# A change to a kernel

A Trainium2 kernel in raw Bass. Each change is traced through the code before it is run; then its result is given, and at the end why.

## The inputs

From the reference program:

~~~python
kernel_name = 'mk_adaln_d1_jaxref_r4_bd0e4c'
~~~

The reference program's inputs, by name, type and shape:

~~~text
L0_attn_hidden_states: float32 [4, 1024, 256]
L0_attn_Wq: float32 [256, 256]
L0_attn_Wk: float32 [256, 256]
L0_attn_Wv: float32 [256, 256]
L0_attn_Wg: float32 [256, 256]
L0_attn_Wo: float32 [256, 256]
L0_attn_lepe_w: float32 [256, 1, 5]
L0_attn_lepe_b: float32 [256]
L0_ffn_router_weight: float32 [32, 256]
L0_ffn_e_score_bias: float32 [32]
L0_ffn_gate_up_proj: float32 [32, 256, 256]
L0_ffn_down_proj: float32 [32, 256, 128]
L0_ffn_shared_gate_w: float32 [256, 256]
L0_ffn_shared_up_w: float32 [256, 256]
L0_ffn_shared_down_w: float32 [256, 256]
L0_c: float32 [4, 256]
L0_wmod: float32 [256, 1536]
~~~

## The kernel

This version passes the check below. Parts that the changes do not touch are left out, as marked.

~~~python
from contextlib import ExitStack
import numpy as np
import concourse.bass as bass
from concourse import mybir
F32 = mybir.dt.float32
I32 = mybir.dt.int32
U32 = mybir.dt.uint32
ALU = mybir.AluOpType
ACT = mybir.ActivationFunctionType
AX_X = mybir.AxisListType.X
PE, DVE, ACTE, SP = mybir.EngineType.PE, mybir.EngineType.DVE, mybir.EngineType.Activation, mybir.EngineType.SP
P = 128
B, S, D = 4, 1024, 256
H, DK = 8, 32
HW = DK // 2
C = D // P
HC = H // C
VW = P + 2
TILES = S // P
# ... lines 20 to 25 stand in the diff
TAPS = 5
PAD = TAPS // 2
E, I, TOPK = 32, 128, 6
WCOLS = C * 2 * I + D
# ... lines 30 to 37 left out
REGION = T + P
BLOCKS = T * TOPK // P + E
OUT_ROWS = TOPK * T
BUF = 8
# ... lines 42 to 48 stand in the diff
UNROLL = LAPS * BUF
DUO = 2
DUOS = BLOCKS // DUO
# ... lines 52 to 55 left out
PART = TPH
PARTS = NT // PART
# ... lines 58 to 68 stand in the diff
UNIT_LOADS = FIRST_UNIT * LAPS
def adaln_block_kernel(nc, x, w_q, w_k, w_v, w_g, w_o, lepe_w, lepe_b, w_router, e_bias, w_experts,
                       w_sg, w_su, w_sd, c_t, w_mod, rope_dim, consts, rank_consts, out):
    ctx = ExitStack()
    with ctx:
# ... lines 74 to 77 left out
        def sem(name):
            return ctx.enter_context(nc.semaphore(name))
        rows = nc.dram_tensor("expert_rows", ((E + 1) * REGION, ROW), F32, kind="Internal").ap()
        h2_cols = nc.dram_tensor("h2_cols", (PARTS - 2, P, C, HALF), F32, kind="Internal").ap()
        outs = nc.dram_tensor("expert_outs", (OUT_ROWS, D), F32, kind="Internal").ap()
        gate_rows = nc.dram_tensor("gate_rows", (1, B, 2, D), F32, kind="Internal").ap()
        ps_narrow = psum("ps_narrow", [P, 2, 512])
        ps_wide = psum("ps_wide", [P, 2, 2, 512])
        ps_kv = psum("ps_kv", [P, C, 512])
        x2 = sb("x2", [P, NT, D])
        mod_row = sb("mod_row", [P, B, 2, D])
        cst = sb("cst", [P, 2 * P + HC])
        ident = cst[:, 0:P]
        kv_mask = cst[:, P:2 * P]
        den_mask = cst[:, 2 * P:2 * P + HC]
        rcst = sb("rcst", [P, 2 * P + E + TILES + BLOCKS + 1])
        before = rcst[:, 0:P]
# ... lines 95 to 111 left out
        at = [0]
        def take(*shape, overlay=None, rows_=P):
            n = int(np.prod(shape))
            o = at[0] if overlay is None else overlay
            if overlay is None:
                at[0] += n
            assert o + n <= ARENA, (o, n)
            v = arena[0:rows_, o:o + n]
            if len(shape) == 2:
                v = v.rearrange("p (a b) -> p a b", a=shape[0])
            if len(shape) == 3:
                v = v.rearrange("p (a b c) -> p a b c", a=shape[0], b=shape[1])
            return v
        wall = take(E, WCOLS)
# ... lines 126 to 132 stand in the diff
        wv = take(C, D)
        wg = take(C, D)
        rdim = take(2, S)
        vt = take(C, S + 2 * PAD)
# ... lines 137 to 149 left out
        num = take(HALVES, C, HALF)
        gates4 = take(2, D, overlay=num_at, rows_=B)
        signs4 = take(2, D, overlay=num_at + 2 * D, rows_=B)
        qt = take(C, S)
        gt = take(C, S)
        lepe_at = at[0]
        lepe = take(C, S)
# ... lines 157 to 165 stand in the diff
        at[0] = max(at[0], wall_end)
        wr = take(C, E)
        mod_col = take(4 * C, B)
        h2t_at = at[0]
        h2t = take(C, S)
# ... lines 171 to 177 stand in the diff
        wmod = take(C, MOD, overlay=h2t_at)
        assert C * MOD <= C * S + TILES * D
# ... lines 180 to 194 left out
        mask, planes, not_first = (take(TILES, E) for _ in range(3))
        slot8 = take(TILES, 8)
        tok = take(TILES)
# ... lines 198 to 200 left out
        routing_end, at[0] = at[0], routing_at
# ... lines 202 to 204 left out
        at[0] = max(at[0], routing_end, blocks_end + C * HALF)
# ... lines 206 to 212 left out
        at[0] = max(at[0], ring_at + 2 * C * HALF)
# ... lines 214 to 230 left out
        mid = ([late[0], late[2]] + [take(C, HALF, overlay=h2_at + i * C * HALF) for i in range(2)]
               + [tail_in[1], take(C, HALF, overlay=h2_at)])
        rope_rows = take(2, TILES, HW, overlay=rope_at)
        moments = take(TPH, 6, overlay=rope_at + 2 * TILES * HW)
# ... lines 235 to 241 stand in the diff
        s_x_first, s_x_rest = [sem(f"s_x_first_in{hf}") for hf in range(HALVES)], sem("s_x_rest_in")
# ... lines 243 to 248 left out
        s_h2p = {i: sem(f"s_h2_part_in{i}") for i in range(PARTS) if i not in (2, 3)}
        s_out = sem("s_out_written")
        s_cond, s_mod_sums = sem("s_condition_silu"), sem("s_modulation_summed")
        s_gates, s_gates_out = sem("s_gates_bounded"), sem("s_gates_stored")
        s_mod_row, s_bcol = sem("s_mod_rows"), sem("s_mod_columns")
# ... lines 254 to 264 left out
        s_qk, s_qkread, s_vt, s_g = sem("s_qk_rotated"), sem("s_qk_read"), sem("s_vt_copied"), sem("s_g_copied")
# ... lines 266 to 275 stand in the diff
        s_x2 = sem("s_x2_added")
# ... lines 277 to 282 left out
        s_mask, s_rank, s_taken, s_slot = sem("s_chosen"), sem("s_ranked"), sem("s_ranks_taken"), sem("s_slots")
# ... lines 284 to 296 left out
        s_wgu = sem("s_block_weights_copied")
# ... lines 298 to 303 stand in the diff
        block = ctx.enter_context(nc.Block())
# ... lines 305 to 334 left out
        def _(sp):
            for hf in range(HALVES):
                sp.dma_start(x2[:, hf * TPH:(hf + 1) * TPH, :], x_v[0][:, hf * TPH:(hf + 1) * TPH, :]).then_inc(s_x_first[hf], 16)
            for dst, src in MOD_LOADS:
                sp.dma_start(dst, src).then_inc(s_w_mod, 16)
            for dst, src in PROJ_LOADS:
                sp.dma_start(dst, src).then_inc(s_w_proj, 16)
            for dst, src in GATE_LOADS:
                sp.dma_start(dst, src).then_inc(s_w_gates, 16)
            for dst, src in LOADS:
                sp.dma_start(dst, src).then_inc(s_w, 16)
            for b in range(1, B):
                sp.dma_start(x2[:, b * TILES:(b + 1) * TILES, :], x_v[b]).then_inc(s_x_rest, 16)
# ... lines 348 to 382 left out
            def write_padding(e):
                first = nc.values_load(pad_at[0:1, e:e + 1], engines=(SP,), min_val=0, max_val=E * REGION - P,
# ... lines 385 to 403 left out
            for b in range(B - 1):
                sp.wait_ge(s_scat[b], 16 * TILES * TOPK)
# ... lines 406 to 420 left out
            sp.wait_ge(s_scat[B - 1], 16 * TILES * TOPK)
# ... lines 422 to 428 left out
            for g in range(HALFWAY + 1, HALFWAY + 1 + BUF):
# ... lines 430 to 433 left out
                if g - HALFWAY - 1 < EARLY_IN:
# ... lines 435 to 456 stand in the diff
            last_out = nc.gpsimd.to_reg(OUT_ROWS - 1)
            def scatter_row(b, n):
                t, k = n // TOPK, n % TOPK
# ... lines 460 to 465 left out
            def wait_rows(b):
                pool.wait_ge(s_slot, b + 2)
                pool.wait_ge(s_hrow, 1 + (b + 1) * PAIRS)
            def scatter_through_round(b):
# ... lines 470 to 490 left out
                pool.wait_ge(s_gp, r * HALVES + 2)
# ... lines 492 to 508 stand in the diff
                pool.wait_ge(s_wo, r * HALVES + 2)
                scatter_rows(b, 46, TILES * TOPK)
# ... lines 511 to 554 left out
            for j in range(BLOCKS):
# ... lines 556 to 561 left out
                if j % EVERY == EVERY - 1 and n < TILES * TOPK:
# ... lines 563 to 569 stand in the diff
            def shared_silu(i):
                act.wait_ge(s_sg, i + 1)
                nc.scalar.activation(mid[i], ps_wide[:, 0], ACT.Silu).then_inc(s_sgs, 1)
            def norm_sums(norm, b, dump):
# ... lines 574 to 576 left out
                for t in range(TILES):
                    if norm == 1 and t % TPH == 0:
                        act.wait_ge(s_x2, b * HALVES + t // TPH + 1)
# ... lines 580 to 589 left out
                for t in range(TILES):
                    last = nc.scalar.activation(dump[:, t:t + 1, :], x2[:, b * TILES + t:b * TILES + t + 1, :], ACT.Square,
                                                bias=neg_mean[:, t:t + 1], accum_out=squares[:, t:t + 1])
# ... lines 593 to 600 left out
            def scaled(to, b, at_norm, done):
                for t in range(TILES):
                    col = slice(at_norm * TILES + t, at_norm * TILES + t + 1)
                    last = nc.scalar.activation(to[:, t:t + 1, :], x2[:, b * TILES + t:b * TILES + t + 1, :], ACT.Identity,
                                                bias=shifts[:, col], scale=rs_y[:, col])
# ... lines 606 to 615 left out
            for t in range(TPH):
                last = nc.scalar.activation(lepe_rows[:, t:t + 1, :], x2[:, t:t + 1, :], ACT.Square,
                                            bias=neg_means[:, t:t + 1], accum_out=sq[:, t:t + 1])
# ... lines 619 to 627 left out
            def body(b, front, back, follows):
                def copy_h1(b, p):
                    act.wait_ge(s_tr, b * PAIRS + p + 1)
                    for c in range(C):
                        last = nc.scalar.activation(h1t[:, c, p * 2 * P:(p + 1) * 2 * P],
                                                    ps_narrow[:, p % 2, c * 2 * P:(c + 1) * 2 * P], ACT.Identity,
                                                    bias=mod_col[:, c, b:b + 1], scale=mod_col[:, C + c, b:b + 1])
                    last.then_inc(s_h1, 1)
                def copy_v(hf):
                    act.wait_ge(s_kvt, b * HALVES + hf + 1)
                    nc.scalar.copy(v_sb[:, hf * TPH:(hf + 1) * TPH, :, 0:P],
                                   ps_kv[:].rearrange("p a (t c n) -> p (a t) c n", c=C, n=P)).then_inc(s_kvc, 1)
# ... lines 640 to 645 left out
                def copy_g(hf, slot):
                    act.wait_ge(s_gp, b * HALVES + hf + 1)
                    nc.scalar.copy(gt[:, :, hf * HALF:(hf + 1) * HALF], ps_wide[:, slot]).then_inc(s_g, 1)
                def copy_g_narrow():
                    act.wait_ge(s_gp, HALVES)
                    nc.scalar.copy(gt[:, :, HALF:S], ps_narrow[:]).then_inc(s_g, 1)
                if b == 0:
# ... lines 653 to 656 left out
                    nc.scalar.copy(rope_rows.rearrange("p i t n -> p (i t n)"), ps_kv[:, 0, 0:2 * TILES * HW]).then_inc(s_rope, 1)
# ... lines 658 to 665 left out
                def copy_h2(p):
# ... lines 667 to 670 left out
                    for c in range(C):
                        last = nc.scalar.activation(h2t[:, c, p * 2 * P:(p + 1) * 2 * P],
                                                    ps_narrow[:, p % 2, c * 2 * P:(c + 1) * 2 * P], ACT.Identity,
                                                    bias=mod_col[:, 2 * C + c, a:a + 1], scale=mod_col[:, 3 * C + c, a:a + 1])
# ... lines 675 to 678 left out
                def copy_rows(p):
                    if p == 0 and a >= 2:
                        act.wait_ge(s_scat[a - 2], 16 * TILES * TOPK)
# ... lines 682 to 693 stand in the diff
                if front:
# ... lines 695 to 701 left out
                if back:
                    second_norm(a)
                    if front:
                        copy_v(1)
                    else:
                        shared_silu(1)
# ... lines 708 to 718 stand in the diff
                if front and back:
                    copy_g(1, 1)
                if front and not back:
# ... lines 722 to 746 stand in the diff
                    copy_rows(3)
                if follows:
# ... lines 749 to 755 stand in the diff
            rounds(act, body)
            for i in range(2, BEFORE):
                shared_silu(i)
            def copy_rows_of(p):
                act.wait_ge(s_xbt, p + 1)
                nc.scalar.copy(xbt[:, p % 2, :], ps_narrow[:, p % 2]).then_inc(s_xbc, 1)
            def silu(p):
                if p < 2:
                    act.wait_ge(s_gu, p + 1)
                else:
                    act.wait_ge(s_y, p - 1)
# ... lines 767 to 774 left out
            def unit_silu(n):
                act.wait_ge(s_ug, n + 1)
                nc.scalar.activation(unit_mid, ps_kv[:, 0].rearrange("p (c n) -> p c n", c=C), ACT.Silu).then_inc(s_us, 1)
            act.wait_ge(s_slot, B + 1)
# ... lines 779 to 784 left out
            for p in range(DUOS):
                if p + 2 < DUOS:
                    act.wait_ge(s_xbt, p + 3)
                    copy_weights(p + 2)
                    copy_rows_of(p + 2)
# ... lines 790 to 803 stand in the diff
            pe.wait_ge(s_w_mod, WAIT_MOD)
# ... lines 805 to 817 left out
            def second_columns():
                for m in range(2 * C):
                    for c in range(C):
                        first = 3 * D + m * P
# ... lines 822 to 882 left out
            def body(b, front, back, follows):
# ... lines 884 to 904 left out
                def turn_rows(p):
                    if p == 1:
                        pe.wait_ge(s_lgm, b)
                    elif p == 2:
                        pe.wait_ge(s_hrow, 1 + a * PAIRS + 2)
                    elif p == 3 and front:
                        pe.wait_ge(s_taken, b + 1)
                    for i in range(2):
                        tok = slice((2 * p + i) * P, (2 * p + i + 1) * P)
                        for c in range(C):
                            last = nc.tensor.transpose(row_bank(p)[:, i * D + c * P:i * D + (c + 1) * P],
                                                       h2t[:, c, tok], ident)
                    last.then_inc(s_rowt, 1)
                def project_rows(w, lhs, hf, slot, done):
                    for i in range(TPH):
                        for c in range(C):
                            first = (hf * TPH + i) * P
# ... lines 922 to 949 left out
                def rank():
                    pe.wait_ge(s_mask, b)
# ... lines 952 to 967 stand in the diff
                    if p == 1:
                        pe.wait_ge(s_taken, b + 1)
                        if first:
                            pe.wait_ge(s_bcol, 2)
                    if p >= 2:
                        pe.wait_ge(s_h1, (b + 1) * PAIRS + p - 1)
                    turn(xhat, s_xhat, s_tr, (b + 1) * PAIRS, p)
                first = b == 0
# ... lines 976 to 1050 left out
                if not front:
                    for p in range(PAIRS):
                        turn_rows(p)
                    shared_down(1)
                    rank()
                    shared_up(2)
# ... lines 1057 to 1062 stand in the diff
                                      start=(t == 0), stop=(t == TILES - 1))
                    last.then_inc(s_kv, 1)
                    if back:
                        turn_rows(0)
                        turn_rows(1)
                    else:
                        second_columns()
                    pe.wait_ge(s_kvm, b + 1)
# ... lines 1071 to 1104 stand in the diff
                        turn_next(1)
                        if back:
                            turn_next(2)
# ... lines 1108 to 1133 left out
            def gate_up(p):
                pe.wait_ge(s_xbc, p + 1)
                bank = gate_up_bank(p)
                for i in range(DUO):
                    for half in range(2):
                        for c in range(C):
                            first = c * 2 * I + half * I
# ... lines 1141 to 1211 left out
            def sum_planes(n):
                if n >= 2:
                    pe.wait_ge(s_read, n - 1)
                shares = TAIL[n] in LAST
                pe.wait_ge(s_fin_pe[n], 16 * len(BY_PE[n]))
                for a in range(2):
                    for k in BY_PE[n]:
                        last = mm(summed[n % 2][:, a], ident, fin[n % FIN][k][:, 2 * a:2 * a + 2, :],
                                  start=(k == BY_PE[n][0]), stop=(k == BY_PE[n][-1] and not shares))
                if shares:
                    last = shared_down_onto(TAIL[n], summed[n % 2])
                last.then_inc(s_acc, 1)
            def shared_gate_up(i):
# ... lines 1225 to 1235 stand in the diff
            v = nc.vector
            linked = [0]
            def link(ins):
                ins.then_inc(s_link, 1)
                linked[0] += 1
                dve.wait_ge(s_link, linked[0])
            def alone():
                v.memset(spare_v[:], 0.0)
            def inverse_roots(lo, hi):
                both = slice(lo * TILES, hi * TILES)
                var, y, tmp = rs_v[:, both], rs_y[:, both], rs_t[:, both]
                link(v.tensor_scalar(var, sq[:, both], 1.0 / D, EPS, ALU.mult, ALU.add))
                link(v.tensor_scalar(y.bitcast(I32), var.bitcast(I32), -0.5, RSQRT_SEED, ALU.mult, ALU.add))
                for _ in range(3):
                    link(v.tensor_tensor(tmp, y, y, ALU.mult))
# ... lines 1251 to 1257 stand in the diff
            v.memset(not_first[:, :, 0:1], 0.0)
            v.memset(score[:, :, E:E + 2], SENTINEL).then_inc(s_slot, 1)
            v.memset(vt[:, :, 0:PAD], 0.0).then_inc(s_taken, 1)
            v.memset(vt[:, :, PAD + S:PAD + S + PAD], 0.0)
# ... lines 1262 to 1281 left out
            v.tensor_scalar(mod_col[:, C:2 * C, :], ps_narrow[:, 0, C * B:2 * C * B].rearrange("p (m b) -> p m b", b=B),
                            1.0, None, ALU.add).then_inc(s_bcol, 1)
            def bound_gates():
# ... lines 1285 to 1289 left out
                v.scalar_tensor_tensor(gates4, signs4, -1.0, gates4, ALU.add, ALU.mult).then_inc(s_gates, 1)
            def second_columns():
# ... lines 1292 to 1294 left out
                v.tensor_scalar(mod_col[:, 3 * C:4 * C, :], sums[:, C:2 * C], 1.0, None, ALU.add).then_inc(s_bcol, 1)
            def gate_of(n):
                return mod_row[:, n * PART // TILES, 1:2, :].to_broadcast([P, PART, D])
            def shared_mid(i):
                dve.wait_ge(s_sgs, i + 1)
                dve.wait_ge(s_su, i + 1)
                v.tensor_tensor(mid[i], mid[i], ps_wide[:, 1], ALU.mult).then_inc(s_sm, 1)
            def shared_add(i):
                dve.wait_ge(s_sd, i + 1)
                by_tile = ps_kv[:].rearrange("p a (t d) -> p (a t) d", d=D)
                part = x2[:, ORDER[i] * PART:(ORDER[i] + 1) * PART, :]
                link(v.tensor_tensor(by_tile, by_tile, gate_of(ORDER[i]), ALU.mult))
                v.tensor_tensor(part, part, by_tile, ALU.add).then_inc(s_sx, 1)
            def body(b, front, back, follows):
                a = b - 1
                def rotate_rows(hf, slot, n):
                    tiles = slice(hf * TPH, (hf + 1) * TPH)
# ... lines 1312 to 1372 left out
                def take_ranks():
                    dve.wait_ge(s_rank, b)
                    v.tensor_tensor(comb, ps_narrow[:, 1, 0:TILES * E].rearrange("p (t e) -> p t e", e=E),
                                    base1[:, None, :].to_broadcast(wide), ALU.add).then_inc(s_taken, 1)
                    dve.wait_ge(s_taken, b + 1)
                    link(v.tensor_tensor(comb, comb, mask, ALU.mult))
                def slots():
                    if a >= 2:
                        dve.wait_ge(s_scat[a - 2], 16 * TILES * TOPK)
                    slot_i = slots_i[a % 2]
                    v.tensor_copy(seen[:, 0, :], seen[:, TILES, :])
                    for t in range(TILES):
                        last = v.max(slot8[:, t, :], comb[:, t, :])
                    link(last)
                    v.tensor_scalar(slot_i[:, :, 0:TOPK], slot8[:, :, 0:TOPK], -1.0, None, ALU.add)
                    link(v.tensor_tensor(comb, prob, mask, ALU.mult))
                    link(v.tensor_reduce(psm, comb, AX_X, ALU.add))
                def rows_of_slots():
# ... lines 1391 to 1399 left out
                    v.tensor_scalar(tok, tok, float(S), None, ALU.add).then_inc(s_slot, 1)
                def convolve(taps):
                    for j in taps:
                        for c in range(C):
                            last = v.scalar_tensor_tensor(lepe[:, c], vt[:, c, j:j + S], lw[:, c, j:j + 1], lepe[:, c],
                                                          ALU.mult, ALU.add)
                        if j < TAPS - 1:
                            link(last)
# ... lines 1408 to 1436 stand in the diff
                if first:
# ... lines 1438 to 1443 left out
                    v.tensor_scalar(pad_row[:, D:ROW].rearrange("p (e n) -> p e n", n=2).bitcast(U32)[:, :, 1],
                                    pad_no.to_broadcast([P, E]), float(OUT_ROWS - T), None, ALU.add).then_inc(s_pad_row, 1)
# ... lines 1446 to 1449 left out
                    convolve(range(1, 2))
                    rotate(1, 1, 3, False)
                    rotate(1, 0, 4, True)
                    mask_kv()
# ... lines 1454 to 1464 stand in the diff
                    dve.wait_ge(s_squares[1], b)
                    if follows:
# ... lines 1467 to 1470 left out
                    convolve(range(1, 2))
                    rotate(1, 1, 3, True)
                    rotate(1, 0, 4, False)
# ... lines 1474 to 1483 stand in the diff
                    dve.wait_ge(s_squares[1], b)
# ... lines 1485 to 1491 left out
                    shared_mid(2)
                    slots()
                    rows_of_slots()
                if front:
# ... lines 1496 to 1501 stand in the diff
                        count_blocks(0, ps_narrow[:, 1])
# ... lines 1503 to 1505 left out
            def count_blocks(late_half, ps):
                dve.wait_ge(s_cnt, late_half + 1)
                ei = ecol_i[:, 2 * late_half:2 * late_half + 2]
                if late_half:
                    v.tensor_scalar(put_f[:], block_no[0:1, 0:UNROLL], -1.0, float(FULL + UNROLL - 1), ALU.mult, ALU.add)
                    link(v.tensor_tensor(pad_f[:], ps[0:1, E:2 * E], base1[0:1, :], ALU.add))
                    v.tensor_scalar(pad_at[:], pad_f[:], -1.0, None, ALU.add).then_inc(s_table, 1)
                link(v.tensor_scalar(ei[:, 0:1], ps[0:E, 0:1], float(P - 1 if late_half else 0), None, ALU.add))
                link(v.tensor_scalar(ei[:, 1:2], ei[:, 0:1], P.bit_length() - 1, None, ALU.arith_shift_right))
                if late_half:
                    link(v.tensor_copy(ecol[:, 3:4], ei[:, 1:2]))
                    v.tensor_tensor(ecol[:, 4:5], ecol[:, 3:4], ecol[:, 2:3], ALU.subtract).then_inc(s_nb, 1)
# ... lines 1518 to 1536 left out
            def make_table(late_half, ps):
                dve.wait_ge(s_find, late_half + 1)
                tab_f, to = tab_of[late_half], slice(late_half * FULL, (late_half + 1) * FULL)
# ... lines 1540 to 1561 left out
            def weigh(p):
                dve.wait_ge(s_y, p + 1)
# ... lines 1564 to 1569 left out
            def unit_multiply(n):
                dve.wait_ge(s_uu, n + 1)
                v.tensor_tensor(unit_mid, unit_mid, ps_kv[:, 0].rearrange("p (c n) -> p c n", c=C), ALU.mult).then_inc(s_um, 1)
            def unit_add(n):
# ... lines 1574 to 1577 left out
                part = x2[:, first_tile:first_tile + UNIT, :]
                link(v.tensor_tensor(by_tile, by_tile, gate_of(ORDER[i])[:, 0:UNIT, :], ALU.mult))
                v.tensor_tensor(part, part, by_tile, ALU.add).then_inc(s_ux, 1)
# ... lines 1581 to 1587 left out
            for p in range(DUOS):
# ... lines 1589 to 1600 left out
                if at == DUOS_OF - 1 and p < 3 * DUOS_OF:
                    (count_blocks, compare_blocks, make_table)[p // DUOS_OF](1, ps_kv[:, 0])
# ... lines 1603 to 1611 stand in the diff
                part = x2[:, ORDER[TAIL[n]] * PART:(ORDER[TAIL[n]] + 1) * PART, :]
                dve.wait_ge(s_acc, n + 1)
# ... lines 1614 to 1628 stand in the diff
    def get(name):
        return np.asarray(inputs[name])
    def columns(w):
        return np.ascontiguousarray(w.T.reshape(-1, P, w.shape[0]).transpose(1, 0, 2))
# ... lines 1633 to 1678 left out
~~~

## The check

Each version is built for the chip and then run in the instruction-level simulator with its race detector on. The run must end, and the outputs must be finite and agree with the reference within bounds. A version can fail by a data race, a semaphore race, a deadlock, NaN or inf, wrong values, a read of memory that it has not written, or a refusal by the build. The simulator fills memory that was never written with NaN and refuses most reads of bytes that still belong to an earlier tile.

## Change 1, to the kernel above

~~~diff
--- before.py
+++ after.py
@@ -20,6 +20,8 @@
 HALF = 512
 HALVES = S // HALF
 TPH = HALF // P
+KW = P + HC
+WIDE = TPH - 1
 PAIRS = TILES // 2
 T = B * S
 NT = T // P
@@ -42,7 +44,7 @@
 ROUNDS = BLOCKS // BUF
 FIN = 4
 AHEAD = 16
-BY_PE = [[3, 4, 5] if n in (3, 5, 7) else [4, 5] for n in range(8)]
+BY_PE = [[4, 5] if n in (0, 4) else [3, 4, 5] for n in range(8)]
 BY_DVE = [[k for k in range(TOPK) if k not in by_pe] for by_pe in BY_PE]
 EVERY = 3
 LAPS = 2
@@ -58,11 +60,14 @@
 ORDER = [0, 1, PARTS - 2, PARTS - 1] + list(range(2, PARTS - 2))
 BEFORE = 5
 LAST, AMONG = [BEFORE], [BEFORE + 1, BEFORE + 2]
-TAIL = [0, 1, 2, LAST[0], 3, 4] + AMONG
+TAIL = [0, 1, 2, 3, LAST[0], 4] + AMONG
 UNIT = PART // 2
 UNITS = [(i, n) for i in AMONG for n in range(PART // UNIT)]
 assert sorted(TAIL) == list(range(PARTS))
 CLEAR = FIN - 1
+UNDER = (E - 1) * WCOLS // (PART * D) - CLEAR * TOPK
+LATEST = 2
+MIDDLE = 3
 FULL = (T - S) * TOPK // P - E
 assert FULL == BLOCKS // 2 and FULL % UNROLL == 0
 FIRST_UNIT = FULL // UNROLL - len(UNITS)
@@ -126,7 +131,7 @@
         wall_end = at[0]
         at[0] = 0
         fin = [[take(PART, D) for _ in range(TOPK)] for _ in range(FIN)]
-        assert at[0] <= wall_end and CLEAR * PART * TOPK * D <= (E - 1) * WCOLS
+        assert at[0] <= wall_end and 0 < UNDER < TOPK
         at[0] = 0
         wq = take(C, D)
         wk = take(C, D)
@@ -157,9 +162,10 @@
         lepe_rows = take(TILES, D, overlay=lepe_at)
         vsum_h = take(C, HALVES)
         vsum = take(C)
-        kvm = take(C, P)
-        ksm = take(C, HC)
-        rden = take(TILES * H)
+        vneg = take(C)
+        kvk = take(C, KW)
+        vrows = take(C, P)
+        rden = take(TILES, C, HC)
         wo_g = take(C, D)
         h1_at = at[0]
         h1t = take(C, S)
@@ -171,7 +177,7 @@
         yb_first = take(BUF, D, overlay=h2t_at)
         h2_at = at[0]
         h2 = take(TILES, D)
-        rden_x = take(TILES, D, overlay=h2_at)
+        attended = take(TILES, D, overlay=h2_at)
         wgu = take(4, DOWN, overlay=h2_at)
         hrow_at = at[0]
         hrow_odd = take(TILES, ROW)
@@ -235,7 +241,6 @@
         mean_var = take(TPH, 2, overlay=rope_at + 2 * TILES * HW + TPH * 6)
         slots_i = [sb(f"slot_i{n}", [P, TILES, TOPK], U32) for n in range(2)]
         spare_v, spare_a = sb("spare_v", [P, 1]), sb("spare_a", [P, 4])
-        s_spare = sem("s_spare_zeroed")
         meta = sb("meta", [P, METAS, 2])
         meta_i = meta[:].bitcast(U32)
         s_w_mod, s_w_proj, s_w = sem("s_modulation_in"), sem("s_projections_in"), sem("s_weights_in")
@@ -266,10 +271,8 @@
         s_vsum = sem("s_v_summed")
         s_kv = sem("s_kv_summed")
         s_kvm = sem("s_kv_masked")
-        s_den, s_rden = sem("s_den_summed"), sem("s_rden")
-        s_rdx = sem("s_rden_spread")
-        s_num, s_numc = sem("s_num_summed"), sem("s_num_copied")
-        s_rdb = sem("s_rden_broadcast")
+        s_num, s_att = sem("s_num_and_den_summed"), sem("s_attended_rows")
+        s_attt, s_vrow = sem("s_attended_turned"), sem("s_mean_v_in_rows")
         s_o = sem("s_o_gated")
         s_wo = sem("s_o_projected")
         s_wg = sem("s_wo_gated")
@@ -298,6 +301,7 @@
         s_y, s_yc = sem("s_down"), sem("s_down_weighted")
         s_put = [sem(f"s_outputs_put{i}") for i in range(UNROLL)]
         s_fin = [sem(f"s_outputs_in{i}") for i in range(PARTS)]
+        s_fin_end = sem("s_latest_outputs_in")
         s_fin_pe = [sem(f"s_outputs_in_for_tensor{i}") for i in range(PARTS)]
         s_acc, s_read, s_res = sem("s_planes_summed"), sem("s_planes_read"), sem("s_result")
         summed = [ps_narrow, ps_kv]
@@ -435,22 +439,34 @@
                     load_h2(LAST[g - HALFWAY - 1])
             for g in range(HALFWAY + 1 + BUF, ROUNDS - 1):
                 load_blocks(g, False)
-            def load_planes(n):
-                if n >= FIN:
-                    sp.wait_ge(s_res, n - FIN + 1)
+            def load_plane(n, k):
                 first = ORDER[TAIL[n]] * PART * P
-                for k in BY_PE[n] + BY_DVE[n]:
-                    sp.dma_start(fin[n % FIN][k], outs[k * T + first:k * T + first + PART * P, :].rearrange(
-                        "(p t) d -> p t d", p=P)).then_inc(s_fin_pe[n] if k in BY_PE[n] else s_fin[n], 16)
+                landed = s_fin_pe[n] if k in BY_PE[n] else s_fin_end if (n, k) == (PARTS - 1, LATEST) else s_fin[n]
+                sp.dma_start(fin[n % FIN][k], outs[k * T + first:k * T + first + PART * P, :].rearrange(
+                    "(p t) d -> p t d", p=P)).then_inc(landed, 16)
+            def wait_read(n, k):
+                if k in BY_PE[n]:
+                    sp.wait_ge(s_acc, n + 1)
+                elif k:
+                    sp.wait_ge(s_read, n + 1)
+                else:
+                    sp.wait_ge(s_res, n + 1)
             for u in range(UNROLL):
                 sp.wait_ge(s_put[u], written[u])
             for n in range(CLEAR):
-                load_planes(n)
+                for k in BY_PE[n] + BY_DVE[n]:
+                    load_plane(n, k)
+            for k in range(UNDER):
+                load_plane(CLEAR, k)
+            sp.wait_ge(s_y, DUOS)
+            for k in range(UNDER, TOPK):
+                load_plane(CLEAR, k)
+            for n in range(FIN, PARTS):
+                for k in BY_PE[n] + [k for k in (3, 1, 0, LATEST) if k not in BY_PE[n]]:
+                    wait_read(n - FIN, k)
+                    load_plane(n, k)
             for u in range(UNROLL):
                 sp.wait_ge(s_put[u], 16 * ROUNDS // LAPS)
-            sp.wait_ge(s_y, DUOS)
-            for n in range(CLEAR, PARTS):
-                load_planes(n)
         @block.gpsimd
         def _(pool):
             last_row = nc.gpsimd.to_reg(E * REGION - 1)
@@ -492,17 +508,17 @@
                 scatter_rows(b, 25, 28)
                 pool.wait_ge(s_kv, r + 1)
                 scatter_rows(b, 28, 30)
-                pool.wait_ge(s_num, r * HALVES * C + 1)
+                pool.wait_ge(s_num, r * HALVES + 1)
                 scatter_rows(b, 30, 32)
-                pool.wait_ge(s_num, r * HALVES * C + 3)
+                pool.wait_ge(s_num, r * HALVES + 2)
                 scatter_rows(b, 32, 34)
                 pool.wait_ge(s_rank, r)
                 scatter_rows(b, 34, 36)
                 pool.wait_ge(s_rowt, r * PAIRS)
                 scatter_rows(b, 36, 39)
-                pool.wait_ge(s_rdb, r * HALVES + 1)
+                pool.wait_ge(s_attt, r * HALVES + 1)
                 scatter_rows(b, 39, 41)
-                pool.wait_ge(s_rdb, r * HALVES + 2)
+                pool.wait_ge(s_attt, r * HALVES + 2)
                 scatter_rows(b, 41, 44)
                 pool.wait_ge(s_wo, r * HALVES + 1)
                 scatter_rows(b, 44, 46)
@@ -563,7 +579,7 @@
                     scatter_row(B - 1, n)
         @block.scalar
         def _(act):
-            act.wait_ge(s_spare, 1)
+            act.wait_ge(s_slot, 1)
             nc.scalar.activation(spare_a[:, 1:2], spare_a[:, 3:4], ACT.Silu)
             def alone(n):
                 nc.scalar.copy(spare_a[:, n:n + 1], spare_a[:, 3:4])
@@ -682,12 +698,6 @@
                     act.wait_ge(s_rowt, a * PAIRS + p + 1)
                     nc.scalar.copy(hrows[a % 2][:, 2 * p:2 * p + 2, 0:D],
                                    row_bank(p).rearrange("p (t d) -> p t d", d=D)).then_inc(s_hrow, 1)
-                def copy_num(hf):
-                    for m in range(C):
-                        act.wait_ge(s_num, (b * HALVES + hf) * C + m + 1)
-                        src = ps_kv[:, m] if hf else ps_wide[:, 1, m]
-                        last = nc.scalar.activation(num[:, hf, m], src, ACT.Identity, bias=vsum[:, m:m + 1])
-                    last.then_inc(s_numc, 1)
                 if back:
                     act.wait_ge(s_squares[0], min(b + 2, B))
                     norm_sums(1, a, h2)
@@ -708,11 +718,6 @@
                 if follows and not back:
                     act.wait_ge(s_x_rest, 16 * (B - 1))
                     norm_sums(0, 1, hrow_even[:, :, 0:D])
-                def expand(hf):
-                    act.wait_ge(s_rden, b + 1)
-                    heads = slice(hf * TPH * H, (hf + 1) * TPH * H)
-                    nc.scalar.copy(rden_x[:, hf * TPH:(hf + 1) * TPH, :].rearrange("p t (h n) -> p (t h) n", n=DK),
-                                   rden[:, heads, None].to_broadcast([P, TPH * H, DK])).then_inc(s_rdx, 1)
                 if back:
                     for p in range(PAIRS):
                         copy_h2(p)
@@ -722,25 +727,14 @@
                     copy_v(1)
                     act.wait_ge(s_squares[0], 2)
                     norm_sums(0, 2, hrow_even[:, :, 0:D])
-                    act.wait_ge(s_mod_row, 16)
-                    act.wait_ge(s_vsum, 1)
-                    copy_num(0)
                 if back:
                     exponentials()
                     copy_rows(0)
                     copy_rows(1)
                 if follows:
                     first_norm(b + 1)
-                if front and back:
-                    act.wait_ge(s_vsum, b + 1)
-                    copy_num(0)
-                if front:
-                    expand(0)
-                    expand(1)
                 if back:
                     copy_rows(2)
-                if front:
-                    copy_num(1)
                 if front and not back:
                     copy_g_narrow()
                 if back:
@@ -749,7 +743,7 @@
                     copy_h1(b + 1, 0)
                     copy_h1(b + 1, 1)
                     if back and b + 2 < B:
-                        act.wait_ge(s_rdb, (b + 1) * HALVES)
+                        act.wait_ge(s_attt, (b + 1) * HALVES)
                         norm_sums(0, b + 2, h2)
                     copy_h1(b + 1, 2)
                     copy_h1(b + 1, 3)
@@ -790,14 +784,16 @@
                 silu(p)
                 if unit_at(p) is not None and p % DUOS_OF == 1:
                     unit_silu(unit_at(p))
-            def put_out(n):
-                act.wait_ge(s_res, n + 1)
-                tiles = slice(ORDER[TAIL[n]] * PART, (ORDER[TAIL[n]] + 1) * PART)
+            def put_out(n, at, end, results):
+                act.wait_ge(s_res, results)
+                tiles = slice(ORDER[TAIL[n]] * PART + at, ORDER[TAIL[n]] * PART + end)
                 act.dma_start(out_v[:, tiles, :], x2[:, tiles, :]).then_inc(s_out, 16)
             shared_silu(LAST[0])
-            for n in range(PARTS):
-                put_out(n)
-            act.wait_ge(s_out, 16 * PARTS)
+            for n in range(PARTS - 1):
+                put_out(n, 0, PART, n + 1)
+            put_out(PARTS - 1, 0, PART // 2, PARTS)
+            put_out(PARTS - 1, PART // 2, PART, PARTS + 1)
+            act.wait_ge(s_out, 16 * (PARTS + 1))
         @block.tensor
         def _(pe):
             mm = nc.tensor.matmul
@@ -952,16 +948,20 @@
                     pe.wait_ge(s_hrow, 1 + a * PAIRS + (1 if front else PAIRS))
                     mm(ps_narrow[:, 1, 0:TILES * E], before, mask, start=True, stop=False)
                     mm(ps_narrow[:, 1, 0:TILES * E], ones, seen[:, 0:TILES, :], start=False, stop=True).then_inc(s_rank, 1)
-                def numerator(hf, m):
-                    mm(ps_kv[:, m] if hf else ps_wide[:, 1, m], kvm[:, m, :], qt[:, m, hf * HALF:(hf + 1) * HALF],
-                       start=True, stop=True).then_inc(s_num, 1)
-                def broadcast(hf):
-                    pe.wait_ge(s_rdx, b * HALVES + hf + 1)
+                def numerators(hf):
                     for i in range(TPH):
-                        for m in range(C):
-                            last = nc.tensor.transpose(ps_wide[:, hf, m, i * P:(i + 1) * P],
-                                                       rden_x[:, hf * TPH + i, m * P:(m + 1) * P], ident)
-                    last.then_inc(s_rdb, 1)
+                        tok = slice((hf * TPH + i) * P, (hf * TPH + i + 1) * P)
+                        for c in range(C):
+                            to = ps_wide[:, hf, c, i * KW:(i + 1) * KW] if i < WIDE else ps_kv[:, hf, c * KW:(c + 1) * KW]
+                            last = mm(to, qt[:, c, tok], kvk[:, c, :], start=True, stop=True)
+                    last.then_inc(s_num, 1)
+                def turn_attended(hf):
+                    pe.wait_ge(s_att, b * HALVES + hf + 1)
+                    for i in range(TPH):
+                        for c in range(C):
+                            last = nc.tensor.transpose(ps_wide[:, hf, c, i * P:(i + 1) * P],
+                                                       attended[:, hf * TPH + i, c * P:(c + 1) * P], ident)
+                    last.then_inc(s_attt, 1)
                 def turn_next(p):
                     if p < 2 and back:
                         pe.wait_ge(s_hrow, 1 + a * PAIRS + 3 + p)
@@ -1057,6 +1057,10 @@
                 if front:
                     pe.wait_ge(s_kvc, (b + 1) * HALVES)
                     pe.wait_ge(s_qk, 3 if first else b * 4 + 4)
+                    pe.wait_ge(s_vsum, b + 1)
+                    for c in range(C):
+                        last = mm(ps_wide[:, 1 if first else 0, 0, c * P:(c + 1) * P], vneg[:, c:c + 1].to_broadcast([P, P]), ident, start=True, stop=True)
+                    last.then_inc(s_vrow, 1)
                     for c in range(C):
                         for t in range(TILES):
                             last = mm(ps_kv[:, c, 0:P + 1], k_sb[:, t, c * P:(c + 1) * P], v_sb[:, t, c, 0:P + 1],
@@ -1071,34 +1075,25 @@
                     if first:
                         pe.wait_ge(s_qk, 4)
                     pe.wait_ge(s_g, 1 if first else b * HALVES + HALVES)
-                    for t in range(TILES):
-                        if t in (0, 2, 4):
-                            numerator(t // TPH, t // 2 % C)
-                        for c in range(C):
-                            last = mm(ps_wide[:, 0, 0, t * H + c * HC:t * H + (c + 1) * HC], qt[:, c, t * P:(t + 1) * P],
-                                      ksm[:, c, :], start=True, stop=True)
-                    last.then_inc(s_den, 1)
-                    if back:
-                        rank()
-                        turn_rows(2)
-                    numerator(1, 1)
-                    broadcast(0)
+                    numerators(0)
+                    numerators(1)
                     if first:
-                        pe.wait_ge(s_numc, 1)
-                        broadcast(1)
                         pe.wait_ge(s_bcol, 2)
                         for m in range(C):
                             for c in range(C):
                                 last = mm(ps_narrow[:, m], wg[:, c, m * P:(m + 1) * P], h1t[:, c, HALF:S],
                                           start=(c == 0), stop=(c == C - 1))
                         last.then_inc(s_gp, 1)
+                    else:
+                        rank()
+                        turn_rows(2)
+                    turn_attended(0)
+                    if back and follows:
+                        turn_next(0)
+                    turn_attended(1)
                     if back:
                         turn_rows(3)
-                        pe.wait_ge(s_numc, b * HALVES + 1)
-                        broadcast(1)
-                        if follows:
-                            turn_next(0)
-                    if first:
+                    else:
                         pe.wait_ge(s_g, HALVES)
                         turn_next(0)
                     if follows:
@@ -1225,11 +1220,12 @@
                 shared_gate(i)
                 shared_up(i)
             pe.wait_ge(s_xbc, DUOS)
-            sum_planes(0)
             pe.wait_ge(s_hm, DUOS)
+            for n in range(MIDDLE):
+                sum_planes(n)
             pe.wait_ge(s_yc, BLOCKS)
             shared_gate_up(LAST[0])
-            for n in range(1, PARTS):
+            for n in range(MIDDLE, PARTS):
                 sum_planes(n)
         @block.vector
         def _(dve):
@@ -1251,7 +1247,7 @@
                     link(v.scalar_tensor_tensor(tmp, tmp, -0.5, var, ALU.mult, ALU.mult))
                     link(v.scalar_tensor_tensor(y, tmp, 1.5, y, ALU.add, ALU.mult))
                 v.tensor_tensor(shifts[:, both], neg_means[:, both], y, ALU.mult).then_inc(s_rs, 1)
-            v.memset(spare_a[:], 0.0).then_inc(s_spare, 1)
+            v.memset(spare_a[:], 0.0)
             link(v.memset(pad_row[:], 0.0))
             v.memset(seen[:, 0, :], 0.0)
             link(v.memset(not_first, 1.0))
@@ -1408,29 +1404,47 @@
                         else:
                             last.then_inc(s_conv, 1)
                 def mask_kv():
+                    dve.wait_ge(s_vrow, b + 1)
+                    v.tensor_tensor(vrows, ps_wide[:, 1 if first else 0, 0, 0:D].rearrange("p (c n) -> p c n", c=C), kv_mask[:, None, :].to_broadcast([P, C, P]), ALU.mult)
                     dve.wait_ge(s_kv, b + 1)
                     for c in range(C):
-                        v.tensor_tensor(kvm[:, c], ps_kv[:, c, 0:P], kv_mask, ALU.mult)
-                        last = v.tensor_scalar(ksm[:, c], den_mask, ps_kv[:, c, P:P + 1], None, ALU.mult)
+                        v.tensor_scalar(kvk[:, c, P:KW], den_mask, ps_kv[:, c, P:P + 1], None, ALU.mult)
+                    for c in range(C):
+                        link(v.tensor_tensor(kvk[:, c, 0:P], ps_kv[:, c, 0:P], kv_mask, ALU.mult))
+                        last = v.scalar_tensor_tensor(kvk[:, c, 0:P], vrows[:, c], ps_kv[:, c, P:P + 1], kvk[:, c, 0:P],
+                                                      ALU.mult, ALU.add)
                     last.then_inc(s_kvm, 1)
-                def invert_den():
-                    dve.wait_ge(s_den, b + 1)
-                    link(v.tensor_scalar(rden, ps_wide[:, 0, 0, 0:TILES * H], float(S), None, ALU.add))
-                    v.reciprocal(rden, rden).then_inc(s_rden, 1)
+                def attend(hf):
+                    dve.wait_ge(s_num, b * HALVES + hf + 1)
+                    first_t, last_t = hf * TPH, hf * TPH + WIDE
+                    in_wide = ps_wide[:, hf, :, 0:WIDE * KW].rearrange("p c (t n) -> p c t n", n=KW)
+                    in_kv = ps_kv[:, hf, 0:C * KW].rearrange("p (c n) -> p c n", n=KW)
+                    v.tensor_scalar(rden[:, first_t:last_t].rearrange("p t c h -> p c t h"), in_wide[:, :, :, P:KW],
+                                    float(S), None, ALU.add)
+                    link(v.tensor_scalar(rden[:, last_t], in_kv[:, :, P:KW], float(S), None, ALU.add))
+                    link(v.reciprocal(rden[:, first_t:last_t + 1], rden[:, first_t:last_t + 1]))
+                    for c in range(C):
+                        v.tensor_tensor(attended[:, first_t:last_t, c * P:(c + 1) * P].rearrange("p t (h n) -> p t h n", n=DK),
+                                        in_wide[:, c, :, 0:P].rearrange("p t (h n) -> p t h n", n=DK),
+                                        rden[:, first_t:last_t, c, :, None].to_broadcast([P, WIDE, HC, DK]), ALU.mult)
+                    v.tensor_tensor(attended[:, last_t].rearrange("p (c h n) -> p c h n", c=C, n=DK),
+                                    in_kv[:, :, 0:P].rearrange("p c (h n) -> p c h n", n=DK),
+                                    rden[:, last_t, :, :, None].to_broadcast([P, C, HC, DK]), ALU.mult).then_inc(s_att, 1)
                 def close_o(hf):
-                    dve.wait_ge(s_numc, b * HALVES + hf + 1)
-                    dve.wait_ge(s_rdb, b * HALVES + hf + 1)
-                    link(v.tensor_tensor(num[:, hf], num[:, hf], ps_wide[:, hf], ALU.mult))
+                    dve.wait_ge(s_attt, b * HALVES + hf + 1)
                     if hf == 0:
                         dve.wait_ge(s_conv, b + 1)
-                    link(v.tensor_tensor(num[:, hf], num[:, hf], lepe[:, :, hf * HALF:(hf + 1) * HALF], ALU.add))
+                    for c in range(C):
+                        link(v.scalar_tensor_tensor(num[:, hf, c], ps_wide[:, hf, c], vneg[:, c:c + 1],
+                                                    lepe[:, c, hf * HALF:(hf + 1) * HALF], ALU.subtract, ALU.add))
                     dve.wait_ge(s_g, b * HALVES + hf + 1)
                     v.tensor_tensor(num[:, hf], num[:, hf], gt[:, :, hf * HALF:(hf + 1) * HALF], ALU.mult).then_inc(s_o, 1)
                 def gate_projection():
                     v.tensor_tensor(wo_g, wo, mod_row[:, b:b + 1, 0, :].to_broadcast([P, C, D]), ALU.mult).then_inc(s_wg, 1)
                 def sum_v():
                     dve.wait_ge(s_tap, b + 1)
-                    v.tensor_tensor(vsum, vsum_h[:, :, 0], vsum_h[:, :, 1], ALU.add).then_inc(s_vsum, 1)
+                    link(v.tensor_tensor(vsum, vsum_h[:, :, 0], vsum_h[:, :, 1], ALU.add))
+                    v.tensor_scalar(vneg, vsum, -1.0 / S, None, ALU.mult).then_inc(s_vsum, 1)
                 wide = [P, TILES, E]
                 first = b == 0
                 hurry, tabled = front and back, front and back and not follows
@@ -1454,11 +1468,11 @@
                     dve.wait_ge(s_squares[0], 2)
                     inverse_roots(0, 1)
                     second_columns()
-                    convolve(range(2, 3))
+                    attend(0)
+                    attend(1)
+                    convolve(range(2, TAPS))
                     dve.wait_ge(s_mod_row, 16)
                     gate_projection()
-                    invert_den()
-                    convolve(range(3, TAPS))
                 elif hurry:
                     rotate(0, 0, 1, True)
                     rotate(0, 1, 2, False)
@@ -1474,10 +1488,10 @@
                     convolve(range(2, 4))
                     softmax()
                     choose()
+                    attend(0)
+                    attend(1)
+                    take_ranks()
                     convolve(range(4, TAPS))
-                    invert_den()
-                    take_ranks()
-                    slots()
                 else:
                     shared_mid(0)
                     make_table(0, ps_narrow[:, 1])
@@ -1496,6 +1510,7 @@
                     close_o(0)
                     close_o(1)
                     if hurry:
+                        slots()
                         rows_of_slots()
                     add_o(0)
                     if tabled:
@@ -1603,9 +1618,10 @@
             weigh(DUOS - 2)
             weigh(DUOS - 1)
             def add_planes(n):
-                dve.wait_ge(s_fin[n], 16 * len(BY_DVE[n]))
+                planes = [k for k in BY_DVE[n] if (n, k) != (PARTS - 1, LATEST)]
+                dve.wait_ge(s_fin[n], 16 * len(planes))
                 f = fin[n % FIN]
-                for k in BY_DVE[n][1:]:
+                for k in planes[1:]:
                     link(v.tensor_tensor(f[0], f[0], f[k], ALU.add))
             def close(n):
                 f = fin[n % FIN]
@@ -1614,15 +1630,28 @@
                 v.tensor_tensor(f[0], f[0], summed[n % 2][:].rearrange("p a (t d) -> p (a t) d", d=D), ALU.add).then_inc(s_read, 1)
                 dve.wait_ge(s_read, n + 1)
                 link(v.tensor_tensor(f[0], f[0], gate_of(ORDER[TAIL[n]]), ALU.mult))
-                v.tensor_tensor(part, part, f[0], ALU.add).then_inc(s_res, 1)
-            add_planes(0)
-            close(0)
-            add_planes(1)
-            shared_mid(LAST[0])
-            close(1)
-            for n in range(2, PARTS):
+                last = v.tensor_tensor(part, part, f[0], ALU.add)
+                if n < PARTS - 1:
+                    last.then_inc(s_res, 1)
+                else:
+                    link(last)
+            def close_latest():
+                n, half = PARTS - 1, PART // 2
+                f = fin[n % FIN][LATEST]
+                first = ORDER[TAIL[n]] * PART
+                dve.wait_ge(s_fin_end, 16)
+                for at in (0, half):
+                    link(v.tensor_tensor(f[:, at:at + half], f[:, at:at + half], gate_of(ORDER[TAIL[n]])[:, 0:half], ALU.mult))
+                    part = x2[:, first + at:first + at + half, :]
+                    v.tensor_tensor(part, part, f[:, at:at + half], ALU.add).then_inc(s_res, 1)
+            for n in range(MIDDLE):
                 add_planes(n)
                 close(n)
+            shared_mid(LAST[0])
+            for n in range(MIDDLE, PARTS):
+                add_planes(n)
+                close(n)
+            close_latest()
 def kernel(**inputs):
     import concourse.bacc as bacc
     from concourse.bass_utils import run_bass_kernel_spmd
~~~

### Trace

1. Hunks in order.
 - Constants: KW = 132, WIDE = 3, new BY_PE and TAIL, UNDER, LATEST, MIDDLE.
 - Arena: kvm/ksm become vneg, kvk, vrows; rden reshaped; rden_x becomes attended at h2_at.
 - Semaphores: s_spare, s_den, s_rden, s_rdx, s_numc, s_rdb go; s_att, s_attt, s_vrow, s_fin_end come.
 - SP: plane loads waited one by one. Pool: waits on s_num and s_attt.
 - ACT: start wait on s_slot; copy_num and expand dropped; last output put in halves.
 - PE: vneg rows, token-major numerators, turn_attended, reordered turn_rows/turn_next, sum_planes 1 and 2 earlier.
 - DVE: mask_kv, attend, close_o, sum_v, moved slots, close_latest.

2. Start. Does `act.wait_ge(s_slot, 1)` cover the spare_a memset? The first s_slot increment sits on the later score memset of the same DVE queue, which the Trainium skill calls strict FIFO, with a linked memset between. Covered.

3. Algebra. The vneg matmul gives out[m,n] = vneg[n], vneg = -sumV/S. kvk = kv·mask + ksum·vneg·mask. Attended is q(kv - ksum·mean)/den, with den = S + q·ksum; adding mean (`subtract` of vneg) gives (q·kv + S·mean)/den, the old quotient. `ps_wide[:, hf, c] - vneg + lepe` is in channel layout after the transpose. Correct.

4. Shapes. Three tiles × 132 = 396 columns fit a 512-column bank; ps_kv takes 2 × 132 = 264. rden holds 8·2·4 = 64 as before. The views of attend's multiplies are [3,4,32] and [2,4,32], three free dimensions. Each DVE operation takes one PSUM tensor; the ps_kv column in mask_kv is a pointer scalar. Each matmul is a start=True group by itself, so cleared bits in a shared bank lose no sum.

5. Does the vneg row matmul overwrite an unread G projection? Round 0 uses slot 1, later rounds slot 0, before the s_g wait. It does follow `pe.wait_ge(s_kvc, (b + 1) * HALVES)`, that is copy_v(1). From copy_v(1) on, ACT's printed lines have only copy_g(1,1) or copy_g_narrow, so copy_g(0) is earlier and finished. G half 1 is in slot 1 for later rounds and in ps_narrow for round 0. No clash. The rotations use ps_wide too: s_qk 3 in round 0 covers `rotate(1, 1, 3...)`, slot 1; b*4+4 covers slot 0.

6. Is s_vsum raised before DVE blocks on s_vrow? In round 0 no sum_v follows mask_kv in the printed lines down to gate_projection, while the old ACT needed s_vsum for copy_num(0). In the hurry branch the calls of sum_v and mask_kv are in omitted lines; their order cannot be shown.

7. mask_kv RAW. vrows is followed by `link` on kvk before it is read; kvk[0:P] is linked before its in-place update. s_kvm on the last operation releases PE, which then overwrites ps_wide and ps_kv. vneg in close_o is ordered through s_vsum, PE, s_vrow. Closed.

8. Who else holds attended's bytes? Back work in h2 by ACT ends before copy_g(1,1); PE numerators wait s_g b*2+2, and attend waits s_num. In round 0 wmod overlaps h2, but PE second_columns precedes the numerators. The next ACT dump into h2 waits s_attt (b+1)*2, after both transposes. Closed. gates4 overlays num: DVE waits s_mod_row 16 before close_o, replacing the ACT wait.

9. Banks: turn_attended(hf) waits s_att b*2+hf+1, so ps_wide[hf] has been read. Next-round writes to ps_kv follow PE's wait on s_att b*2+2. rank writes ps_narrow 1 after s_hrow; turn_rows(2) waits +2, turn_next(0) waits +3, turn_rows(3) waits s_taken. row_bank is omitted, but those waits fit turn_rows(2) in bank 0 and turn_rows(3) in bank 1.

10. Cycle check, middle round b=2. PE: numerators, rank, turn_rows(2), turn_attended(0), turn_next(0), turn_attended(1), turn_rows(3). turn_next(0) needs copy_rows(2) and first_norm(3) on ACT; neither needs turn_rows(3). DVE does attend 0, 1, then take_ranks, whose s_rank is issued before any s_att wait. No cycle. Moving slots after close_o keeps comb, prob and mask on one engine; an omitted PE count might read seen, but s_slot still rises only in rows_of_slots.

11. Pool counts: s_num and s_attt rise twice per round; waits r*2+1 and r*2+2 match.

12. Planes. WCOLS = 768; 31·768 = 23808; 23808//1024 = 23; UNDER = 23-18 = 5. Planes 0..22 end at 23552, below the last expert's weights; plane 23 waits s_y DUOS. For n=4, k=4,5 wait s_acc 1, k=3,1,2 wait s_read 1, k=0 waits s_res 1: each is the last reader. For n=7, s_fin[7] gets k=1,0 = 32, matching planes [0,1]; k=2 raises s_fin_end to 16.

13. sum_planes(1) now writes ps_kv after s_hm DUOS rather than s_yc BLOCKS. Could weigh still read ps_kv? The unit work in ps_kv runs in laps 3..6 of 14. Shared gate-up into ps_wide is what waits s_yc, which points to down results there; gate_up_bank and weigh's bank are omitted. sum_planes(2) waits s_read 1, raised by close(0) before shared_mid. TAIL[4] = 5 is LAST, after shared_gate_up. No cycle.

14. s_res: n=0..6 gives 7, close_latest gives 8 and 9; put_out waits 8 and 9; s_out 16·9. close(7) links its x2 update before close_latest reads it.

15. The arena pieces replaced here take 258 floats more; ARENA is omitted. No fault is found. The riskiest access is the vneg row matmul into ps_wide, closed by the s_kvc and s_qk waits; next is sum_planes(1) in ps_kv. The forecast is a pass.

Verdict before the run: it passes the check (chance of passing: 84 in 100).

### Result

The version passed the check. It also gave the right result on a Trainium2 chip.

## Why change 1 passed

A near version failed with a data race:

~~~text
PsumBankConflict: PSUM bank conflict (core 0): DVE READ(ps_kv) and the earlier PE WRITE(ps_kv) both use PSUM bank 6, partitions 0-31, and nothing orders them: the earlier instruction is PE instruction #106 and engine DVE is only synchronized with PE instructions through #98.
Prior Instruction I-6303 :  PE Matmult out=[dt.float32@ps_kv_set:[[1024, 128], [1, 129]]] in=[dt.float32@arena_set+10020:[[40544, 128], [1, 129]], dt.float32@arena_set+7944:[[40544, 128], [1, 128]]] start_tensor_calc=False stop_tensor_calc=True tile_size=(128, 128) tile_position=(0, 0) 
[cut]
~~~

From that version to this one:

~~~diff
--- before.py
+++ after.py
@@ -1060,5 +1060,5 @@
                     pe.wait_ge(s_vsum, b + 1)
                     for c in range(C):
-                        last = mm(ps_kv[:, c, 2 * P:3 * P], vneg[:, c:c + 1].to_broadcast([P, P]), ident, start=True, stop=True)
+                        last = mm(ps_wide[:, 1 if first else 0, 0, c * P:(c + 1) * P], vneg[:, c:c + 1].to_broadcast([P, P]), ident, start=True, stop=True)
                     last.then_inc(s_vrow, 1)
                     for c in range(C):
@@ -1406,5 +1406,5 @@
                 def mask_kv():
                     dve.wait_ge(s_vrow, b + 1)
-                    v.tensor_tensor(vrows, ps_kv[:, :, 2 * P:3 * P], kv_mask[:, None, :].to_broadcast([P, C, P]), ALU.mult)
+                    v.tensor_tensor(vrows, ps_wide[:, 1 if first else 0, 0, 0:D].rearrange("p (c n) -> p c n", c=C), kv_mask[:, None, :].to_broadcast([P, C, P]), ALU.mult)
                     dve.wait_ge(s_kv, b + 1)
                     for c in range(C):
~~~

The easiest place to break was the new mean-V row product. DVE reads it in `mask_kv` after `s_vrow`, while PE goes straight on to the K·V matmuls into `ps_kv[:, c, 0:P + 1]`. No PE wait stands between them.

In the near version the row product sat in `ps_kv[:, c, 2 * P:3 * P]`: other columns, the same banks. The message fits: DVE was synchronized through PE #98, and #106 writes 129 columns with stop set. Eight instructions on is the count of `t` for c = 0, so #98 is likely the product that raises `s_vrow`, and #106 the last K·V matmul of the first bank. The Trainium skill's PSUM page gives the rule: two engines must be kept apart by bank and quadrant, even at disjoint columns.

The passing line writes `ps_wide[:, 1 if first else 0, 0, c * P:(c + 1) * P]`, a different bank from the K·V sums. PE's numerators return to `ps_wide` only after `pe.wait_ge(s_kvm, b + 1)`, which `mask_kv` raises after reading the rows. The `ps_kv` reads in `mask_kv` come after `dve.wait_ge(s_kv, b + 1)`. The destinations of `turn_rows` and `second_columns`, issued before the `s_kvm` wait, are left out.

The trace in hindsight. Step 7 decided it, with step 5 for earlier users of the slot. Neither tested DVE's row read against the K·V matmuls issued meanwhile.

Step 8, "The next ACT dump into h2 waits s_attt", is false in general: `back and b + 2 < B` with B = 4 holds for round 1 alone. The dump of `norm_sums(1, a, h2)` instead waits on `s_x2`, which also orders it.

Step 10, "s_slot still rises only in rows_of_slots", is false: the starting `score` memset raises it once. No wait is affected. The same step's "keeps comb, prob and mask on one engine" is false for `mask`, which PE reads in `rank`, and for `prob`, which ACT writes in `exponentials`; `slots` only reads both, and the next `exponentials` waits `s_lgm`, which DVE raises after `slots`, so the move adds no hazard there.

Steps 6, 9, 10, 13 and 15 leaned on left-out lines: the hurry order, `row_bank`, a PE count, the banks of `gate_up_bank` and `weigh`, and `ARENA`. The pass and the right chip result leave no failure from these doubts in those runs.

To carry over. When a small PE product is added for DVE to read while PE runs on, check that PE's next writes avoid its PSUM bank and quadrant until a wait covers the read; disjoint columns are not enough.
